# A change to a kernel

A Trainium2 kernel in Tile for eight cores. Each change is traced through the code before it is run; then its result is given, and at the end why.

## The inputs

From the reference program:

~~~python
kernel_name = 'mk_sandwich_d1_jaxref_r8_4fcaf9'
~~~

The reference program's inputs, by name, type and shape, before any split over the cores:

~~~text
L0_attn_x: bfloat16 [32, 256, 128]
L0_attn_in_proj_w: bfloat16 [128, 512]
L0_attn_conv_w: bfloat16 [256, 1, 3]
L0_attn_conv_b: bfloat16 [256]
L0_attn_x_proj_w: bfloat16 [256, 288]
L0_attn_dt_proj_w: bfloat16 [256, 256]
L0_attn_dt_proj_b: bfloat16 [256]
L0_attn_out_proj_w: bfloat16 [256, 128]
L0_attn_A_log: bfloat16 [256, 16]
L0_attn_D_param: bfloat16 [256]
L0_ffn_gate_w: bfloat16 [16, 128]
L0_ffn_Wg: bfloat16 [16, 256, 128]
L0_ffn_Wu: bfloat16 [16, 256, 128]
L0_ffn_Wd: bfloat16 [16, 128, 256]
L0_ffn_Ws_g: bfloat16 [256, 128]
L0_ffn_Ws_u: bfloat16 [256, 128]
L0_ffn_Ws_d: bfloat16 [128, 256]
~~~

## The kernel

This version passes the check below.

~~~python
import numpy as np
import ml_dtypes
from concourse import mybir
import concourse.bass as bass
A = mybir.AluOpType
F = mybir.ActivationFunctionType
X = mybir.AxisListType.X
BF = mybir.dt.bfloat16
F32 = mybir.dt.float32
U32 = mybir.dt.uint32
def input_shard_spec():
    return {"L0_attn_x": (("core_a", "core_b", "hbm"), None, None)}
def kernel(tc, ins, outs):
    nc = tc.nc
    out = outs[0]
    I = {k.replace("L0_attn_", "").replace("L0_ffn_", ""): v for k, v in ins.items()}
    bf = ml_dtypes.bfloat16
    eye = np.eye(128, dtype=np.float32)
    cb_np = np.zeros((128, 128 + 32), np.float32)
    cb_np[:, :128] = eye
    cb_np[:, 128:160] = np.arange(1, 33)[None, :]
    const_b = nc.inline_tensor(cb_np.astype(bf), name="const_b")
    cf_np = np.zeros((128, 128 + 8 + 4 + 4), np.float32)
    cf_np[:, 140:144] = -0.5
    cf_np[:, :128] = eye
    cf_np[:, 128:136] = (np.arange(128)[:, None] % 8 == np.arange(8)[None])
    cf_np[:, 136:140] = (np.arange(128)[:, None] // 32 == np.arange(4)[None])
    const_f = nc.inline_tensor(cf_np, name="const_f")
    with tc.sbuf_pool(name="w", bufs=1) as wp, \
            tc.sbuf_pool(name="a", bufs=2) as ap_, \
            tc.sbuf_pool(name="po", bufs=1) as po, \
            tc.sbuf_pool(name="sc", bufs=3) as sp, \
            tc.psum_pool(name="rep", bufs=2) as prep_, \
            tc.psum_pool(name="yp", bufs=1) as pyp, \
            tc.psum_pool(name="mi", bufs=3) as pm:
        V, S, G, T = nc.vector, nc.scalar, nc.gpsimd, nc.tensor
        xall = wp.tile([128, 8, 128], BF, name="xall")
        xv = I["x"].rearrange("b (p s) d -> p b (s d)", s=2)
        xw = xall[:].rearrange("p (b s) d -> p b (s d)", s=2)
        nc.sync.dma_start(out=xw[:, 0:2], in_=xv[:, 0:2])
        cw = wp.tile([128, 256, 3], BF, name="cw")
        nc.scalar.dma_start(out=cw[:].rearrange("p c k -> p (c k)"),
                          in_=I["conv_w"].rearrange("c o k -> o (c k)").to_broadcast([128, 768]))
        win = wp.tile([128, 512], BF, name="win")
        nc.scalar.dma_start(out=win[:], in_=I["in_proj_w"][:, :])
        alog = wp.tile([128, 2, 16], BF, name="alog")
        nc.sync.dma_start(out=alog[:], in_=I["A_log"].rearrange("(k p) n -> p k n", p=128))
        cb = wp.tile([128, 160], BF, name="cb")
        nc.sync.dma_start(out=cb[:], in_=const_b[:, :])
        cf = wp.tile([128, 144], F32, name="cf")
        nc.scalar.dma_start(out=cf[:], in_=const_f[:, :])
        wx = wp.tile([128, 2, 288], BF, name="wx")
        nc.sync.dma_start(out=wx[:], in_=I["x_proj_w"].rearrange("(k p) n -> p k n", p=128))
        wdt = wp.tile([128, 2, 256], BF, name="wdt")
        nc.sync.dma_start(out=wdt[:], in_=I["dt_proj_w"].rearrange("(k p) n -> p k n", p=128))
        cbr = wp.tile([1, 256], BF, name="cbr")
        nc.scalar.dma_start(out=cbr[:], in_=I["conv_b"].rearrange("(o c) -> o c", o=1))
        vecs = wp.tile([128, 2, 2], BF, name="vecs")
        with nc.allow_non_contiguous_dma(reason="tiny"):
            for i, k in enumerate(("dt_proj_b", "D_param")):
                nc.sync.dma_start(out=vecs[:, i, :], in_=I[k].rearrange("(k p) -> p k", p=128))
        wxT = wp.tile([128, 2, 256], BF, name="wxT")
        nc.sync.dma_start_transpose(out=wxT[:], in_=I["x_proj_w"][:, 0:256])
        nc.sync.dma_start(out=xw[:, 2:4], in_=xv[:, 2:4])
        wob = wp.tile([128, 8, 2, 128], BF, name="wob")
        G.memset(wob[:].rearrange("p a b c -> p (a b c)").bitcast(F32), 0.0)
        wgT = wp.tile([128, 16, 256], BF, name="wgT")
        wuT = wp.tile([128, 16, 256], BF, name="wuT")
        wdT = wp.tile([128, 2, 16, 128], BF, name="wdT")
        wsT = wp.tile([128, 2, 256], BF, name="wsT")
        wsd = wp.tile([128, 2, 128], BF, name="wsd")
        gwT = wp.tile([128, 16], BF, name="gwT")
        def small_loads():
            for j in range(4):
                nc.sync.dma_start(out=wob[32 * j:32 * j + 32, :, j % 2, :],
                                  in_=I["out_proj_w"].rearrange("(g e) m -> g e m", e=8))
            nc.sync.dma_start_transpose(out=gwT[:], in_=I["gate_w"][:, :])
            nc.sync.dma_start_transpose(out=wsT[:, 0, :], in_=I["Ws_g"][:, :])
            nc.sync.dma_start_transpose(out=wsT[:, 1, :], in_=I["Ws_u"][:, :])
            nc.sync.dma_start_transpose(out=wsd[:], in_=I["Ws_d"][:, :])
        def big_load(i, after):
            hf, e0 = i // 3, 8 * (i // 3)
            if i % 3 < 2:
                w_ = (wgT, wuT)[i % 3]
                S.copy(w_[0:1, e0, 0:1], after)
                nc.sync.dma_start_transpose(out=w_[:, e0:e0 + 8].rearrange("p e f -> p (e f)"),
                                            in_=I[("Wg", "Wu")[i % 3]][e0:e0 + 8].rearrange("e f d -> (e f) d"))
            else:
                for k in range(2):
                    S.copy(wdT[0:1, k, e0, 0:1], after)
                for k in range(2):
                    nc.sync.dma_start_transpose(
                        out=wdT[:, k, e0:e0 + 8].rearrange("p e m -> p (e m)"),
                        in_=I["Wd"][e0:e0 + 8].rearrange("e f d -> (e f) d")[:, 128 * k:128 * k + 128])
        idb = cb[:, 0:128]
        iota = cb[:, 128:160]
        idf = cf[:, 0:128]
        mask8 = cf[:, 128:136]
        mask4 = cf[:, 136:140]
        neghalf = cf[:, 140:144]
        blank = wp.tile([128, 512], BF, name="blank")
        V.memset(blank[:], 0.0)
        def spin(dst, n):
            for _ in range(n):
                T.matmul(dst, lhsT=blank[:, 0:128], rhs=blank[:], start=True, stop=True)
        ones = wp.tile([1, 512], BF, name="ones")
        G.memset(ones[:], 1.0)
        ones32 = wp.tile([32, 256], BF, name="ones32")
        G.memset(ones32[:], 1.0)
        NB, TC = 4, 64
        NT = 256 // TC
        das = [wp.tile([128, 8, 2, TC + 1], F32, name=f"da{i}") for i in range(NB)]
        bbs = [wp.tile([128, 8, 2, TC + 1], BF, name=f"bb{i}") for i in range(NB)]
        for i in range(NB):
            G.memset(das[i][:, :, :, 0:1], 0.0)
            G.memset(bbs[i][:, :, :, 0:1], 0.0)
        dscr = [[nc.dram_tensor(f"dscr{hb}{k}", [NT, 8, 16, 2 * TC], BF) for k in range(2)] for hb in range(2)]
        def ln_stats(srcs, n, eps=1e-5):
            st = ap_.tile([128, n, 6], F32, name="st", bufs=4)
            mv = ap_.tile([128, n, 2], F32, name="mv", bufs=4)
            for i, s_ in enumerate(srcs):
                V.bn_stats(out=st[:, i, :], in_=s_)
            for i in range(n):
                V.bn_aggr(out=mv[:, i, :], in_=st[:, i, :])
            rs = ap_.tile([128, n], F32, name="rs", bufs=4)
            V.tensor_scalar(rs[:], mv[:, :, 1], eps, None, A.add)
            G.tensor_tensor(rs[:], rs[:], neghalf[:, :n], A.pow)
            return mv, rs
        def nmr(mv, rs):
            nm = ap_.tile([128, 4], F32, name="nm", bufs=4)
            V.scalar_tensor_tensor(nm[:, :mv.shape[1]], mv[:, :, 0], -1.0, rs[:], A.mult, A.mult)
            return nm
        def norm(dst, src, mv, rs, i, nm=None):
            if nm is not None and i % 2:
                S.activation(dst, src, F.Identity, bias=nm[:, i:i + 1], scale=rs[:, i:i + 1])
            else:
                V.tensor_scalar(dst, src, mv[:, i, 0:1], rs[:, i:i + 1], A.subtract, A.mult)
        def ln1_stats(hb):
            Ds[hb]["ln1"] = ln_stats([xall[:, 4 * hb + j, :] for j in range(4)], 4)
        def ln1(hb):
            D = Ds[hb]
            mv, rs = D["ln1"]
            xn = ap_.tile([128, 4, 128], BF, name="xn")
            xnT = ap_.tile([128, 2, 258], BF, name="xnT")
            G.memset(xnT[:, :, 0:258:257], 0.0)
            ps = pm.tile([128, 4, 128], BF, name="m")
            nm = nmr(mv, rs) if hb else None
            for j in range(4):
                if hb:
                    S.activation(xn[:, j, :], xall[:, 4 + j, :], F.Identity, bias=nm[:, j:j + 1], scale=rs[:, j:j + 1])
                else:
                    norm(xn[:, j, :], xall[:, j, :], mv, rs, j)
                T.transpose(ps[:, j, :], xn[:, j, :], idb)
            S.copy(xnT[:, :, 1:257].rearrange("p b (t s) -> p b s t", s=2), ps[:].rearrange("p (b s) t -> p b s t", b=2))
            D["xnT"] = xnT
            yield
        Ds = [{}, {}]
        aneg = wp.tile([128, 2, 16], F32, name="aneg")
        winh = wp.tile([128, 512], BF, name="winh")
        wk = wp.tile([128, 3, 256], BF, name="wk")
        def prep_conv():
            V.tensor_scalar(aneg[:], alog[:], 75.0, None, A.min)
            S.activation(aneg[:], aneg[:], F.Exp)
            V.tensor_scalar(winh[:], win[:], 0.5, None, A.mult)
            for k in range(3):
                V.tensor_tensor(wk[:, k, :], winh[:, 0:256], cw[:, :, k], A.mult)
            V.tensor_scalar(cbr[:], cbr[:], 0.5, None, A.mult)
        def pre_a(hb, prep=None):
            D = Ds[hb]
            xnT = D["xnT"]
            u = D["u"] = ap_.tile([128, 2, 512], BF, name="u")
            us = []
            for m in range(2):
                ps = pm.tile([128, 512], F32, name="m")
                T.matmul(ps[:], lhsT=cbr[:, 128 * m:128 * m + 128], rhs=ones[:], start=True, stop=False)
                for k in range(3):
                    T.matmul(ps[:], lhsT=wk[:, k, 128 * m:128 * m + 128], rhs=xnT[:, :, k:k + 256],
                             start=False, stop=(k == 2))
                t_ = sp.tile([128, 512], BF, name="t_")
                S.activation(t_[:], ps[:], F.Tanh)
                us.append((t_, ps))
            yield
            if hb:
                yield
            for m in range(2):
                V.scalar_tensor_tensor(u[:, m, :], us[m][0][:], 1.0, us[m][1][:], A.add, A.mult)
            dt_ = D["dt"] = ap_.tile([128, 2, 512], BF, name="dt_")
            for m in range(2):
                ps = pm.tile([128, 512], F32, name="m")
                for k in range(2):
                    T.matmul(ps[:], lhsT=w2[:, k, 128 * m:128 * m + 128], rhs=u[:, k, :], start=(k == 0), stop=(k == 1))
                S.activation(dt_[:, m, :], ps[:], F.Softplus, bias=vf[:, 0, m:m + 1])
            yield
            if hb:
                yield
            bc = [D.setdefault("br", ap_.tile([128, 512], BF, name="br")), D.setdefault("cr", ap_.tile([128, 512], BF, name="cr"))]
            def bcr(s_):
                ps = pm.tile([128, 512], F32, name="m")
                for k in range(2):
                    T.matmul(ps[:], lhsT=wbr[:, k, s_].rearrange("p n e -> p (n e)"), rhs=u[:, k, :],
                             start=(k == 0), stop=(k == 1))
                (V.tensor_copy if hb == 0 else S.copy)(bc[s_][:], ps[:])
            dtu = D["dtu"] = ap_.tile([128, 2, NT, 2, TC], BF, name="dtu")
            for k in range(2):
                V.tensor_tensor(dtu[:, k].rearrange("p h b t -> p b h t"),
                                dt_[:, k, :].rearrange("p (b h t) -> p b h t", b=2, h=NT),
                                u[:, k, :].rearrange("p (b h t) -> p b h t", b=2, h=NT), A.mult)
            if prep:
                prep(0)
            bcr(0)
            if prep:
                prep(1)
            def keep(th):
                for k in range(2):
                    if (hb, th, k) != (0, 0, 0):
                        nc.sync.dma_start(out=dscr[hb][k][th].rearrange("e g t -> g e t"),
                                          in_=dtu[:, k, th].rearrange("p b t -> p (b t)"))
            D["keep"] = keep
            keep(0)
            yield
            bcr(1)
            if hb:
                for th in range(1, NT):
                    keep(th)
            yield
        def pre_g(hb):
            D = Ds[hb]
            gs = D["gs"] = ap_.tile([128, 8, 128], BF, name="gs")
            qs = []
            for q in range(2):
                ps = pm.tile([128, 4, 128], F32, name="m")
                for e in range(4):
                    for j in range(4):
                        T.matmul(ps[32 * j:32 * j + 32, e, :], lhsT=winh[:, 256 + 4 * q + e:512:8],
                                 rhs=D["xnT"][:, j // 2, 1 + j % 2:257 + j % 2:2],
                                 start=True, stop=True, tile_position=(0, 32 * j))
                t_ = sp.tile([128, 4, 128], BF, name="t_")
                S.activation(t_[:], ps[:], F.Tanh)
                qs.append((t_, ps))
            yield
            yield
            for q, (t_, ps) in enumerate(qs):
                V.scalar_tensor_tensor(gs[:, 4 * q:4 * q + 4, :], t_[:], 1.0, ps[:], A.add, A.mult)
        def pre_c(hb):
            D = Ds[hb]
            cbk = D["cbk"] = ap_.tile([128, 8, 512], BF, name="cbk")
            for e in range(8):
                S.activation(cbk[:, e, :], D["cr"][:], F.Copy, scale=mask8[:, e:e + 1])
                if e % 4 == 3:
                    yield
        last_b = [None]
        hh = {}
        def prep(n, part=None):
            hb, th, q = n // 16, n // 4 % 4, n % 4
            D = Ds[hb]
            if q == 0:
                hh[hb, th] = ap_.tile([128, 32, 2, TC + 1], BF, name="h")
            k, g0 = q // 2, 8 * (q % 2)
            da, b_ = das[n % NB], bbs[n % NB]
            def reps(sel, src):
                ps = prep_.tile([128, 8, 2, TC], F32, name="r")
                for i in range(8):
                    T.matmul(ps[:, i], lhsT=sel[:, g0 + i].rearrange("p n e -> p (n e)"), rhs=src, start=True, stop=True)
                return ps
            if part != 1:
                if q % 2 == 0:
                    ur = D["ur", k] = ap_.tile([128, 16, 2, TC], BF, name="urd", bufs=4)
                    if n != 0:
                        nc.sync.dma_start(out=ur[:].rearrange("p g b t -> p g (b t)"),
                                          in_=dscr[hb][k][th:th + 1].to_broadcast([16, 8, 16, 2 * TC]))
                if n < 2:
                    D["up"] = up = reps(selU, D["dtu"][:, k, th])
            if part == 0:
                return
            if n == 1:
                S.copy(D["ur", k][:, g0:g0 + 8], up[:])
            ps = reps(selA[:, k], D["dt"][:, k, :].rearrange("p (b h t) -> p b h t", b=2, h=NT)[:, :, th, :])
            S.activation(da[:, :, :, 1:TC + 1], ps[:], F.Exp)
            if n == 0:
                V.tensor_copy(D["ur", k][:, g0:g0 + 8], D["up"][:])
            urv = D["ur", k][:, g0:g0 + 8]
            brv = D["br"][:].rearrange("p (b h t) -> p b h t", b=2, h=NT)[:, None, :, th, :].to_broadcast([128, 8, 2, TC])
            if th > 0:
                S.copy(b_[:, :, :, 0:1], hh[hb, th - 1][:, 8 * q:8 * q + 8, :, TC:TC + 1])
            elif hb == 1:
                S.copy(b_[:, :, :, 0:1], blank[:, 0:16].rearrange("p (g b o) -> p g b o", b=2, o=1))
            if n in (16, 18, 20):
                D["late", n] = lambda: V.tensor_tensor(b_[:, :, :, 1:TC + 1], urv, brv, A.mult)
            else:
                last_b[0] = (V if n < 2 else G).tensor_tensor(b_[:, :, :, 1:TC + 1], urv, brv, A.mult)
        def run(n):
            hb, th, q = n // 16, n // 4 % 4, n % 4
            if ("late", n) in Ds[hb]:
                Ds[hb]["late", n]()
            V.tensor_tensor_scan(hh[hb, th][:, 8 * q:8 * q + 8].rearrange("p g b t -> p (g b t)"),
                                 das[n % NB][:].rearrange("p g b t -> p (g b t)"),
                                 bbs[n % NB][:].rearrange("p g b t -> p (g b t)"), 0.0, A.mult, A.add)
        vf = wp.tile([128, 2, 2], F32, name="vf")
        anb = wp.tile([128, 2, 16], BF, name="anb")
        idv = idb.rearrange("p (g e) -> p g e", e=8)
        selU = wp.tile([128, 16, 16, 8], BF, name="selU")
        selA = wp.tile([128, 2, 16, 16, 8], BF, name="selA")
        selD = wp.tile([128, 2, 8, 32], BF, name="selD")
        wbr = wp.tile([128, 2, 2, 16, 8], BF, name="wbr")
        w2 = wp.tile([128, 2, 256], BF, name="w2")
        G.memset(selD[:], 0.0)
        def prep_w():
            V.tensor_scalar(anb[:], aneg[:], -1.0, None, A.mult)
            G.tensor_copy(selU[:, 0:8], idv[:, 0:8, None, :].to_broadcast([128, 8, 16, 8]))
            for k in range(2):
                for g in range(0, 16, 8):
                    G.tensor_tensor(selA[:, k, g:g + 8], idv[:, g:g + 8, None, :].to_broadcast([128, 8, 16, 8]),
                                    anb[:, k, None, :, None].to_broadcast([128, 8, 16, 8]), A.mult)
                    if k == g == 0:
                        G.tensor_copy(selU[:, 8:16], idv[:, 8:16, None, :].to_broadcast([128, 8, 16, 8]))
            ps = pm.tile([128, 2, 256], F32, name="m")
            for m in range(2):
                for k in range(2):
                    T.matmul(ps[:, m, :], lhsT=wxT[:, k, 128 * m:128 * m + 128], rhs=wdt[:, k, :],
                             start=(k == 0), stop=(k == 1))
            V.tensor_copy(w2[:], ps[:])
            for k in range(2):
                V.tensor_copy(wbr[:, k], wx[:, k, 256:288].rearrange("p (s n) -> p s n", s=2)[:, :, :, None]
                              .to_broadcast([128, 2, 16, 8]))
            V.tensor_copy(vf[:], vecs[:])
            for k in range(2):
                V.tensor_scalar(selD[:, k, :, 16 * k:16 * k + 16], idb.rearrange("p (g e) -> p e g", e=8),
                                vf[:, 1, k:k + 1], None, A.mult)
        def contract(hb, th):
            D, h = Ds[hb], hh[hb, th]
            cbk, u = D["cbk"], D["u"]
            R = TC // 2
            if th == 0:
                D["gy"] = po.tile([128, 8, NT, R], BF, name="gy")
            y = pyp.tile([128, R, 8], F32, name="y")
            for e in range(8):
                for k in range(2):
                    for j in range(4):
                        c = 256 * (j // 2) + TC * th + j % 2
                        T.matmul(y[32 * j:32 * j + 32, :, e], lhsT=selD[:, k, e, :],
                                 rhs=u[:, k, c:c + TC - 1:2], start=(e == 0 and k == 0), stop=False,
                                 tile_position=(0, 32 * j), skip_group_check=True)
            if (hb, th) == (1, 3):
                yield
            for r in range(R):
                if r == R // 2:
                    yield
                for j in range(4):
                    b, t = j // 2, 2 * r + j % 2
                    T.matmul(y[32 * j:32 * j + 32, r, :], lhsT=h[:, :, b, 1 + t],
                             rhs=cbk[:, :, 256 * b + TC * th + t], start=False, stop=True,
                             tile_position=(0, 32 * j), skip_group_check=True)
            yield
            yield
            V.tensor_tensor(D["gy"][:, :, th, :], y[:].rearrange("p t e -> p e t"),
                            D["gs"][:, :, R * th:R * th + R], A.mult)
        def post(hb):
            D = Ds[hb]
            def PS(shape, dt=F32, big=False):
                return prep_.tile(shape, dt, name="r") if hb and big else pm.tile(shape, dt, name="m")
            def PT(name, shape, dt=BF, bufs=2):
                return po.tile(shape, dt, name=name, bufs=bufs)
            gy = D["gy"]
            if hb:
                os_ = [prep_.tile([128, 2, 512], F32, name="r") for _ in range(2)]
                oj = [os_[j // 2][:, j % 2, 0:128] for j in range(4)]
                for e in range(8):
                    for j in range(4):
                        T.matmul(oj[j], lhsT=gy[32 * j:32 * j + 32, e].rearrange("p h t -> p (h t)"),
                                 rhs=wob[32 * j:32 * j + 32, e, j % 2, :], start=(e == 0), stop=(e == 7),
                                 tile_position=(32 * j, 0))
            else:
                os_ = [pm.tile([128, 2, 128], F32, name="m") for _ in range(2)]
                oj = [os_[j // 2][:, j % 2, :] for j in range(4)]
                for e in range(8):
                    for i in range(2):
                        T.matmul(os_[i][:].rearrange("p j m -> p (j m)"),
                                 lhsT=gy[64 * i:64 * i + 64, e].rearrange("p h t -> p (h t)"),
                                 rhs=wob[64 * i:64 * i + 64, e].rearrange("p j m -> p (j m)"),
                                 start=(e == 0), stop=(e == 7), tile_position=(64 * i, 0))
            yield
            yield
            groups = ((0, 1), (2, 3)) if hb else ((0, 1, 2, 3),)
            x1 = PT("x1", [128, 4, 128], F32)
            xm = PT("xm", [128, 4, 128], F32)
            xn = PT("xn2", [128, 4, 128])
            xT = PT("xT2", [128, 4, 128])
            ps = PS([128, 4, 128], BF)
            st1 = [ln_stats([oj[j] for j in gr], len(gr)) for gr in groups]
            yield
            st2 = []
            for gr, (mv, rs) in zip(groups, st1):
                nm = nmr(mv, rs)
                for i, j in enumerate(gr):
                    if i % 2 == 0:
                        V.tensor_scalar(xm[:, j, :], xall[:, 4 * hb + j, :], nm[:, i:i + 1], None, A.add)
                    else:
                        S.activation(xm[:, j, :], xall[:, 4 * hb + j, :], F.Identity, bias=nm[:, i:i + 1])
                for i, j in enumerate(gr):
                    V.scalar_tensor_tensor(x1[:, j, :], oj[j], rs[:, i:i + 1], xm[:, j, :], A.mult, A.add)
                st2.append(ln_stats([x1[:, j, :] for j in gr], len(gr)))
            yield
            for gr, (mv, rs) in zip(groups, st2):
                nm = nmr(mv, rs)
                for i, j in enumerate(gr):
                    if hb:
                        norm(xn[:, j, :], x1[:, j, :], mv, rs, i, nm)
                    else:
                        S.activation(xn[:, j, :], x1[:, j, :], F.Identity, bias=nm[:, i:i + 1], scale=rs[:, i:i + 1])
                for j in gr[::2] + gr[1::2]:
                    T.transpose(ps[:, j, :], xn[:, j, :], idb)
            S.copy(xT[:], ps[:])
            lg = PS([128, 4, 16])
            for j in range(4):
                T.matmul(lg[:, j, :], lhsT=xT[:, j, :], rhs=gwT[:], start=True, stop=True)
            yield
            yield
            mx = PT("mx", [128, 4], F32)
            V.tensor_reduce(mx[:], lg[:], axis=X, op=A.max)
            sc = PT("sc", [128, 4, 16], F32)
            V.tensor_tensor(sc[:], lg[:], mx[:, :, None].to_broadcast([128, 4, 16]), A.subtract)
            S.activation(sc[:], sc[:], F.Exp)
            hsh = PT("hsh", [128, 2, 512])
            sh = []
            def shared():
                for f in range(2):
                    pg = PS([128, 512], F32, True)
                    pu = PS([128, 512])
                    for i, p_ in ((0, pg), (1, pu)):
                        T.matmul(p_[:], lhsT=wsT[:, i, 128 * f:128 * f + 128], rhs=xT[:].rearrange("p j t -> p (j t)"),
                                 start=True, stop=True)
                    ge = sp.tile([128, 512], BF, name="ge")
                    up = sp.tile([128, 512], BF, name="t_")
                    S.activation(ge[:], pg[:], F.Gelu)
                    S.copy(up[:], pu[:])
                    sh.append((ge, up))
                if hb:
                    shared2()
            def shared2():
                for f, (ge, up) in enumerate(sh):
                    (G if hb else V).tensor_tensor(hsh[:, f, :], ge[:], up[:], A.mult)
            yield
            sm = PT("sm", [128, 4], F32)
            V.tensor_reduce(sm[:], sc[:], axis=X, op=A.add)
            V.reciprocal(sm[:], sm[:])
            scr = PT("scr", [128, 2, 2, 16], F32)
            V.tensor_tensor(scr[:].rearrange("p s b e -> p b s e"), sc[:].rearrange("p (b s) e -> p b s e", b=2),
                            sm[:].rearrange("p (b s) -> p b s", b=2)[:, :, :, None].to_broadcast([128, 2, 2, 16]), A.mult)
            cur = PS([32, 128, 2])
            for s_ in range(2):
                T.transpose(cur[:, :, s_], scr[:, s_].rearrange("p b e -> p (b e)"), idf)
            cur = cur[:].rearrange("p t s -> p (t s)")
            scb = PT("scb", [128, 2, 2, 16])
            S.copy(scb[:], scr[:])
            if hb:
                yield
                shared()
            yield
            for r in range(4):
                m8 = PT("m8", [32, 8], F32)
                V.max(m8[:], cur)
                nx = PT("tk", [32, 256], F32)
                V.match_replace(nx[:], m8[:], cur, -1.0)
                cur = nx[:]
            pick = PT("tk", [32, 256], F32)
            V.tensor_scalar(pick[:], cur, 0.0, None, A.is_lt)
            pos = PT("tk", [32, 256], F32)
            V.tensor_tensor_scan(pos[:], ones32[:], pick[:], 0.0, A.mult, A.add)
            slot = PT("slot", [32, 256], BF)
            V.tensor_tensor(slot[:], pos[:], pick[:], A.mult)
            ps = PS([128, 2, 2, 16], BF)
            for s_ in range(2):
                T.transpose(ps[:, s_].rearrange("p b e -> p (b e)"), slot[:, s_:256:2], idb[:32, :32])
            yield
            slt = PT("slt", [128, 2, 2, 16])
            V.tensor_copy(slt[:], ps[:])
            P = PT("P", [128, 2, 2, 16, 32], bufs=1)
            xg = PT("xg", [128, 16, 2, 32], bufs=1)
            pt = PT("pt", [128, 8, 2, 128], bufs=1)
            gps = []
            def turn(b):
                ps = PS([128, 4, 2, 128], BF, True)
                for eg in range(4):
                    for s_ in range(2):
                        T.transpose(ps[:, eg, s_, :], P[:, b, s_, 4 * eg:4 * eg + 4].rearrange("p e c -> p (e c)"), idb)
                return ps
            tps = []
            for b in range(2):
                V.tensor_tensor(P[:, b], slt[:, :, b, :, None].to_broadcast([128, 2, 16, 32]),
                                iota[:, None, None, :].to_broadcast([128, 2, 16, 32]), A.is_equal)
                ps = PS([128, 512])
                for s_ in range(2):
                    T.matmul(ps[:], lhsT=xn[:, 2 * b + s_, :], rhs=P[:, b, s_].rearrange("p e c -> p (e c)"),
                             start=(s_ == 0), stop=(s_ == 1))
                gps.append(ps)
            if hb:
                tps.append(turn(0))
                yield
            for b in range(2):
                (S.copy if b == 0 or not hb else V.tensor_copy)(xg[:, :, b, :], gps[b][:].rearrange("p (e c) -> p e c", c=32))
            fo = pyp.tile([128, 4, 128], F32, name="y") if hb else None
            if not hb:
                shared()
                yield
            def fo_shared():
                for j in range(4):
                    for f in range(2):
                        T.matmul(fo[:, j, :], lhsT=hsh[:, f, 128 * j:128 * j + 128], rhs=wsd[:, f, :],
                                 start=(f == 0 and j == 0), stop=False, skip_group_check=True)
            wps = [None]
            def weigh():
                wps = PS([128, 8, 4])
                for b in range(2):
                    for eg in range(4):
                        for s_ in range(2):
                            T.matmul(wps[:, 4 * b + eg, :], lhsT=P[:, b, s_, 4 * eg:4 * eg + 4].rearrange("p e c -> p (e c)"),
                                     rhs=scb[:, s_, b, 4 * eg:4 * eg + 4], start=(s_ == 0), stop=(s_ == 1))
                wm = PT("wm", [128, 8, 4], F32)
                V.tensor_tensor(wm[:], wps[:], mask4[:, None, :].to_broadcast([128, 8, 4]), A.mult)
                iw = PT("iw", [128, 8], F32)
                V.tensor_reduce(iw[:], wm[:], axis=X, op=A.add)
                return iw
            hs = PT("hs", [128, 16, 2, 64], bufs=1)
            gu = {}
            def stage(eg):
                pg = PS([128, 4, 2, 64], F32, True) if eg < 3 or hb else prep_.tile([128, 4, 2, 64], F32, name="r")
                pu = PS([128, 4, 2, 64]) if eg < 3 or hb else prep_.tile([128, 4, 2, 64], F32, name="r")
                for w_, p_ in ((wgT, pg), (wuT, pu)):
                    for e4 in range(4):
                        for f in range(2):
                            T.matmul(p_[:, e4, f, :], lhsT=w_[:, 4 * eg + e4, 128 * f:128 * f + 128],
                                     rhs=xg[:, 4 * eg + e4].rearrange("p b c -> p (b c)"), start=True, stop=True)
                ge = sp.tile([128, 4, 2, 64], BF, name="ge")
                S.activation(ge[:], pg[:], F.Gelu)
                gu[eg] = ge, pu
            def mulhs(eg):
                ge, pu = gu[eg]
                V.tensor_tensor(hs[:, 4 * eg:4 * eg + 4], ge[:], pu[:], A.mult)
            if hb:
                yield
                stage(0)
                S.copy(pt[:, 0:4], tps[0][:])
                mulhs(0)
                stage(1)
                mulhs(1)
                stage(2)
                S.copy(pt[:, 4:8], turn(1)[:])
                iw = weigh()
                fo_shared()
                mulhs(2)
                stage(3)
                mulhs(3)
            else:
                stage(0)
                S.copy(pt[:, 0:4], turn(0)[:])
                yield
                shared2()
                mulhs(0)
                yield
                stage(1)
                yield
                mulhs(1)
                stage(2)
                stage(3)
                S.activation(PT("warm", [128, 1], F32)[:], blank[:, 0:1], F.Exp)
                yield
                mulhs(2)
                S.copy(pt[:, 4:8], turn(1)[:])
                yield
                mulhs(3)
                iw = weigh()
            eo = PT("eo", [128, 8, 128], bufs=1)
            eps = [PS([128, 4, 128]) for b in range(2)]
            for eg in range(4):
                for b in range(2):
                    for f in range(2):
                        for e4 in range(4):
                            T.matmul(eps[b][32 * e4:32 * e4 + 32, eg, :], lhsT=hs[:, 4 * eg + e4, f, 32 * b:32 * b + 32],
                                     rhs=wdT[:, f, 4 * eg + e4, :], start=(f == 0), stop=(f == 1),
                                     tile_position=(0, 32 * e4), skip_group_check=True)
            yield
            for b in range(2):
                if hb and b:
                    for eg in range(4):
                        if eg < 3:
                            S.activation(eo[:, 4 + eg, :], eps[b][:, eg, :], F.Copy, scale=iw[:, 4 + eg:5 + eg])
                        else:
                            V.tensor_scalar(eo[:, 4 + eg, :], eps[b][:, eg, :], iw[:, 4 + eg:5 + eg], None, A.mult)
                elif hb:
                    V.tensor_tensor(eo[:, 4 * b:4 * b + 4, :], eps[b][:],
                                    iw[:, 4 * b:4 * b + 4, None].to_broadcast([128, 4, 128]), A.mult)
                else:
                    for eg in range(4):
                        S.activation(eo[:, 4 * b + eg, :], eps[b][:, eg, :], F.Copy, scale=iw[:, 4 * b + eg:4 * b + eg + 1])
            if not hb:
                yield
                fo = PS([128, 4, 128])
                fo_shared()
            for j in range(4):
                for eg in range(4):
                    T.matmul(fo[:, j, :], lhsT=pt[:, 4 * (j // 2) + eg, j % 2, :],
                             rhs=eo[:, 4 * (j // 2) + eg, :], start=False, stop=(eg == 3), skip_group_check=True)
            yield
            st3 = [ln_stats([fo[:, j, :] for j in gr], len(gr)) for gr in groups]
            yield
            mine = D["mine"] = PT("mine", [128, 4, 128])
            xm = PT("xm", [128, 4, 128], F32)
            for gr, (mv, rs) in zip(groups, st3):
                nm = nmr(mv, rs)
                for i, j in enumerate(gr):
                    if i % 2 == 0:
                        S.activation(xm[:, j, :], x1[:, j, :], F.Identity, bias=nm[:, i:i + 1])
                    else:
                        V.tensor_scalar(xm[:, j, :], x1[:, j, :], nm[:, i:i + 1], None, A.add)
                for i, j in (list(enumerate(gr))[1::2] + list(enumerate(gr))[::2]):
                    V.scalar_tensor_tensor(mine[:, j, :], fo[:, j, :], rs[:, i:i + 1], xm[:, j, :], A.mult, A.add)
        def send(hb, mine):
            every = [ap_.tile([128, 8, 256], BF, name="urd", bufs=4) for b in range(2)]
            ov = out.rearrange("(r b) (p s) d -> p r b (s d)", r=8, s=2)
            with tc.collective(replica_groups=[list(range(8))], shared_outs=[e_[:] for e_ in every], sems=2) as cc:
                for b in range(2):
                    cc.remote_dma_broadcast_einops(every[b][:], mine[:, 2 * b:2 * b + 2].rearrange("p j m -> p (j m)"),
                                                   remote_sem=cc.sems[b], repeat="R p f -> S p R f")
                for b in range(2):
                    cc.wait_inc(cc.sems[b], 16, acquire=[every[b][:]])
            for b in range(2):
                (nc.scalar if b and hb else nc.sync).dma_start(out=ov[:, :, 2 * hb + b], in_=every[b][:])
        def go(*gens):
            for g_ in gens:
                for _ in g_:
                    pass
        def chain(*fs):
            for f_ in fs:
                g_ = f_()
                if g_ is not None:
                    yield from g_
        def cc(hb, th):
            return lambda: contract(hb, th)
        EN = {mybir.EngineType.DVE, mybir.EngineType.PE, mybir.EngineType.Activation}
        with tc.manual_schedule(engines=EN):
            spin(pm.tile([128, 512], F32, name="m")[:], 15)
            ln1_stats(0)
            prep_conv()
            go(ln1(0))
            prep_w()
            pa = pre_a(0, lambda p=0: prep(0, p))
            next(pa), next(pa)
            ln1_stats(1)
            next(pa)
            def go_on():
                go(pa)
            run(0)
            prep(1)
            go_on()
            prep(2)
            prep(3)
            for th in range(1, NT):
                Ds[0]["keep"](th)
            prep(4)
            side = {}
            def at(n, g_):
                side.setdefault(n, []).append(g_)
            at(0, pre_c(0))
            at(1, chain(small_loads))
            at(2, pre_g(0))
            at(4, contract(0, 0))
            at(3, ln1(1))
            for i, n in enumerate((4, 5, 6, 18, 19, 20)):
                at(n, chain(lambda i=i, n=n: big_load(i, Ds[n // 16]["cr"][0:1, i:i + 1])))
            at(6, pre_a(1))
            at(8, contract(0, 1))
            at(12, contract(0, 2))
            at(12, pre_g(1))
            at(13, pre_c(1))
            p0 = chain(cc(0, 3), lambda: post(0))
            at(15, p0)
            at(20, contract(1, 0))
            at(24, contract(1, 1))
            at(27, contract(1, 2))
            B = chain(cc(1, 3), lambda: post(1))
            live = []
            FREEZE = 29
            for n in range(32):
                if n:
                    run(n)
                if n and n + NB < 32:
                    prep(n + NB)
                live += side.pop(n, [])
                if n == 31:
                    next(B)
                live = [g_ for g_ in live if (g_ is p0 and n >= FREEZE) or next(g_, live) is not live]
            tc.hold_ready_signals([list(range(8))], last_b[0].ins)
            live = [g_ for g_ in live if g_ is not p0]
            go(*live)
            for c in "BBBABABBBABABBBAABBABABASBBBB":
                if c == "S":
                    send(0, Ds[0]["mine"])
                else:
                    next(B if c == "B" else p0, None)
            go(p0, B)
            send(1, Ds[1]["mine"])
~~~

## The check

Each version is built for the chip and then run in the instruction-level simulator with its race detector on. The run must end, and the outputs must be finite and agree with the reference within bounds. A version can fail by a data race, a semaphore race, a deadlock, NaN or inf, wrong values, a read of memory that it has not written, or a refusal by the build. The simulator fills memory that was never written with NaN and refuses most reads of bytes that still belong to an earlier tile. Tile gives a tile its slot at its first write; tiles of one tag take their slots in the order in which the code first writes them, while other ready work may be reordered; a deadlock over slots is found when the kernel is built. The race detector takes semaphore waits and drains, with what follows from them, as order. Queue order serves between TensorE's matmuls and transposes, except in the row-tile case below; on another engine it does not order a compute instruction's write after an earlier compute instruction's read, whatever the distance. It also counts as data races, when nothing orders them, two engines on one PSUM bank and 32-partition quadrant, reads included; two matmuls from different row tiles of one tiling mode into one bank and quadrant; and two Pool instructions in which different Q7 cores both read or both write the same 16 partitions, the cores being counted from each operand's start partition. A wait on an engine's compute instruction covers its earlier compute instructions. Most reads of SBUF or PSUM bytes last written under another tensor's name are refused, padding included.

## Change 1, to the kernel above

~~~diff
--- before.py
+++ after.py
@@ -182,6 +182,7 @@
             yield
             if hb:
                 yield
+                yield
             for m in range(2):
                 V.scalar_tensor_tensor(u[:, m, :], us[m][0][:], 1.0, us[m][1][:], A.add, A.mult)
             dt_ = D["dt"] = ap_.tile([128, 2, 512], BF, name="dt_")
@@ -352,6 +353,8 @@
                              tile_position=(0, 32 * j), skip_group_check=True)
             yield
             yield
+            if (hb, th) == (1, 2):
+                yield
             V.tensor_tensor(D["gy"][:, :, th, :], y[:].rearrange("p t e -> p e t"),
                             D["gs"][:, :, R * th:R * th + R], A.mult)
         def post(hb):
@@ -409,7 +412,13 @@
                         S.activation(xn[:, j, :], x1[:, j, :], F.Identity, bias=nm[:, i:i + 1], scale=rs[:, i:i + 1])
                 for j in gr[::2] + gr[1::2]:
                     T.transpose(ps[:, j, :], xn[:, j, :], idb)
-            S.copy(xT[:], ps[:])
+                if hb and gr[0] == 0:
+                    S.copy(xT[:, 0:2], ps[:, 0:2])
+            if hb:
+                yield
+                V.tensor_copy(xT[:, 2:4], ps[:, 2:4])
+            else:
+                S.copy(xT[:], ps[:])
             lg = PS([128, 4, 16])
             for j in range(4):
                 T.matmul(lg[:, j, :], lhsT=xT[:, j, :], rhs=gwT[:], start=True, stop=True)
@@ -486,7 +495,7 @@
                 return ps
             tps = []
             for b in range(2):
-                V.tensor_tensor(P[:, b], slt[:, :, b, :, None].to_broadcast([128, 2, 16, 32]),
+                (V if hb else G).tensor_tensor(P[:, b], slt[:, :, b, :, None].to_broadcast([128, 2, 16, 32]),
                                 iota[:, None, None, :].to_broadcast([128, 2, 16, 32]), A.is_equal)
                 ps = PS([128, 512])
                 for s_ in range(2):
@@ -565,9 +574,9 @@
                 S.activation(PT("warm", [128, 1], F32)[:], blank[:, 0:1], F.Exp)
                 yield
                 mulhs(2)
+                yield
+                mulhs(3)
                 S.copy(pt[:, 4:8], turn(1)[:])
-                yield
-                mulhs(3)
                 iw = weigh()
             eo = PT("eo", [128, 8, 128], bufs=1)
             eps = [PS([128, 4, 128]) for b in range(2)]
@@ -667,7 +676,7 @@
             at(3, ln1(1))
             for i, n in enumerate((4, 5, 6, 18, 19, 20)):
                 at(n, chain(lambda i=i, n=n: big_load(i, Ds[n // 16]["cr"][0:1, i:i + 1])))
-            at(6, pre_a(1))
+            at(5, pre_a(1))
             at(8, contract(0, 1))
             at(12, contract(0, 2))
             at(12, pre_g(1))
@@ -686,13 +695,12 @@
                 if n and n + NB < 32:
                     prep(n + NB)
                 live += side.pop(n, [])
-                if n == 31:
-                    next(B)
                 live = [g_ for g_ in live if (g_ is p0 and n >= FREEZE) or next(g_, live) is not live]
+            next(B)
             tc.hold_ready_signals([list(range(8))], last_b[0].ins)
             live = [g_ for g_ in live if g_ is not p0]
             go(*live)
-            for c in "BBBABABBBABABBBAABBABABASBBBB":
+            for c in "BBBABABBBABABBBBAABBABABASBBBB":
                 if c == "S":
                     send(0, Ds[0]["mine"])
                 else:
~~~

### Trace

1. The diff, hunk by hunk.
 - `pre_a(1)`: one more `yield` between the tanh and `u`. Two "m" tiles and two "t_" tiles stay held across it.
 - `contract(1, 2)`: one more `yield` before the `gy` product. The "y" tile (one slot) is held one trip longer.
 - `post(1)`: `xT` is filled by `S.copy` for 0:2 inside the group loop, then, after a new `yield`, by `V.tensor_copy` for 2:4. Tile `ps` (tag "m", BF, 1 KiB, one bank).
 - `P` of half 0 is now written by `G`.
 - `post(0)`: `turn(1)` moves from before a yield to after `mulhs(3)`. It takes one "m" tile.
 - `at(5, pre_a(1))` replaces 6.
 - `next(B)` moves from inside trip 31 to after the loop. The string gains one B.

2. PSUM budget: tag "r" has 2 slots of 4 KiB (4 banks), "y" 1 bank, "m" 3 banks: 8 banks in all, as before.

3. `pre_a(1)`: does the longer hold starve "m"? Step by step: n=5 matmuls and tanh, n=6 and n=7 empty, n=8 `u` and `dt_`, n=9 empty, n=10 `bcr(0)` and `keep(0)`, n=11 `bcr(1)`. Before the change the matmuls came at n=6, but `u` also at n=8, so `prep(16)` at n=12 still finds `dt`, `dtu` and `br`. Its input `xnT` is set by `ln1(1)` at n=3. `pre_g(0)` takes two "m" tiles at n=2 and its products read them at n=4. `ln1(1)` takes one at n=3 and `S.copy` reads it there. So three slots are free at n=5, and no other generator takes an "m" tile in n=5..7, since `prep` uses "r" and `contract` "y". Of "t_" (three slots), the two of `pre_g(0)` are free at n=4. The move is paid for by the yield.

4. `contract(1, 2)` and `next(B)`: "y" has one slot. The trips are n=27 first half, n=28 second half, n=29 empty, n=30 the new yield, n=31 the V product, after which the generator ends. `contract(1, 3)` first writes "y" in its first step. Had `next(B)` stayed before the live step of trip 31, PE would have been handed a write waiting for a V read that is issued later. It now stands after the loop, so the V product comes first. Is `h` ready? (1,2) uses runs 24..27, and (1,3) touches `h` only from B's second step on, after run 31. The two edits belong together, and the slot order holds.

5. Steps of p0. Counting from n=15, fourteen trips end at n=28: `contract(0,3)` takes three and finishes in the fourth, and trip fourteen does `stage(0)` and `turn(0)`. The rest: s15 `shared2`, `mulhs(0)`; s16 `stage(1)`; s17 `mulhs(1)`, stages 2 and 3; s18 `mulhs(2)`; s19 `mulhs(3)`, `turn(1)`, `weigh`, `eps`; s20 `eo`; s21 `fo`; s22 `st3`; s23 `mine`. That is nine, and the string has nine A before S, so `Ds[0]["mine"]` exists at `send(0, ...)`.

6. Steps of B with the new yield: b1 by `next(B)`; b5 `gy` and `os_`; b7 `st1`; b8 `x1`; b9 transposes; b10 V copy and `lg`; b12 `mx`, `sc`; b13 `cur`; b14 `shared`; b15 the top-k; b16 `P`, `gps`; b17 `xg`; b18 stages and `eps`; b19 `eo` and `fo`; b20 `st3`; b21 `mine`. The string gives: b2 b3 b4 s15 b5 s16 b6 b7 b8 s17 b9 s18 b10 b11 b12 b13 s19 s20 b14 b15 s21 b16 s22 b17 s23 S b18..b21. The extra B absorbs the extra yield.

7. "m" and "r" slots along that order.
 - s15 frees `pu` of stage 0, so no "m" tile is held.
 - b5 takes both "r"; b8's last read of `oj` frees them. s17's stage 3 takes both "r" afterwards, in order.
 - s16 holds one `pu`, freed at the start of s17; s17 leaves `pu` of stage 2 in "m".
 - b9: `ps` joins it, two held. The new hold of `ps` runs over s18, which now takes no "m" tile and frees `pu` 2.
 - b10: the V copy frees `ps`; `lg` takes one, freed in b12. b13: `cur` takes one, kept to b15.
 - s19: `cur`, `turn(1)` and `wps` make three. `eps[0]` and `eps[1]` need the two slots that `S.copy(pt[:, 4:8], ...)` and the `wm` product free. Neither reader waits on later PE work.
 - s20 reads both `eps`, then b14 takes two "m" and two "r". Stage 3's "r" tiles were freed by the gelu in s17 and `mulhs(3)` in s19.
 - b15 frees `cur` and holds the slot-number tile; s21 adds `fo`; b16 reads the slot numbers and takes two `gps`: three in all. b17 and s23 free them before b18.
 No first write stands ahead of the read that frees its slot.

8. Single-slot SBUF tags: `P` of half 1 is written in b16; the last readers of half 0's `P` are `turn(1)` and `weigh` in s19. `pt` is rewritten in b18 and read for half 0 in s21. `xg` is rewritten in b17, last read in s17. The move of `turn(1)` to s19 stays ahead of b16, so it closes.

9. The bank under `xT`: could `S.copy(xT[:, 0:2], ps[:, 0:2])` read while PE transposes columns 2 and 3 into the same bank? The Trainium skill's PSUM page says any two engines on one bank and quadrant collide, whatever the columns. Both accesses name one tile, however, and Tile serializes a same-bank pair of two engines within a tensor. The order is therefore transposes 0 and 1, S copy, transposes 2 and 3, V copy. Does that make a cycle with manual queue order? S issues the norm of j=1, the copy, then the norm of j=3; the copy needs only transposes 0 and 1, whose inputs come from V (j=0) and the earlier S norm. No cycle. All four columns of `xT` are written before `lg` and `shared` read them; for half 0 the `else` still copies all.

10. `P` on `G`: `slt`, `iota` and `P` all lie in SBUF, so the rule that GpSimd cannot touch PSUM is met. The free dims are 2, 16, 32 with broadcasts, the same rank as the `selA` products on `G`. Whether `is_equal` has any restriction on this engine the Trainium skill does not say; it lists no refusal of comparisons. Values 0..32 are exact in bf16. Every operand starts at partition 0, so each Q7 core meets only its own 16 partitions. V's `slt` precedes by a tracked dependency, and the gather matmul follows by one. `G` is outside `EN`, so its instruction is placed when ready; its input needs nothing that comes later. It is traced after `last_b` of `prep(31)` in the same trip, so that handle is unchanged.

11. Could the moved copy of `pt[:, 4:8]` reach `fo` late? s21 reads `pt` after s19 in program order, and the dependency is tracked. Closed.

12. Weighing: the yields, the string and the starting trips agree, and no slot wait points forward. The riskiest access is the S read of `ps` beside PE transposes in one bank, closed by Tile's ordering inside one tile; next is the comparison on `G`, for which no printed rule stands in the way. The forecast is that this version passes.

Verdict before the run: it passes the check (chance of passing: 87 in 100).

### Result

The version was refused by the build.

~~~text
AssertionError: tensor_tensor on nc.gpsimd: is_equal with in0 dt.bfloat16, in1 dt.bfloat16 and out dt.bfloat16 has no Pool-engine datapath: with a floating-point out the Pool engine runs only pow, or add, subtract and mult on floating-point inputs (neuron-cc: NCC_IBIR766 "the Pool engine only supports pow/add/subtract/mult for float TensorTensor", or NCC_IXCG966 / NCC_IXCG083 when in0 is a 32- or 64-bit integer); use nc.vector.tensor_tensor
~~~

## Trying a fix

The build refuses `is_equal` in a GpSimd `tensor_tensor` with bfloat16 inputs and output. The line is the write of `P`: in `post(0)`, `(V if hb else G)` selects `G`, while `slt`, `iota` and `P` are all bfloat16. With a floating-point output that engine accepts only `pow`, or add, subtract and mult on floating-point inputs. Step 10 settled memory and core placement, but left the comparison open. The repair here can compare on an engine that has the operation in `tensor_tensor`. The message names `nc.vector.tensor_tensor`, which half 1 already uses with the same operands, so only the engine choice goes back. The other printed `G.tensor_tensor` calls use `A.pow` or `A.mult`, including `selA`, the `bbs` products and half 1 of `hsh`; they need no change.

~~~diff
--- before.py
+++ after.py
@@ -496,5 +496,5 @@
             tps = []
             for b in range(2):
-                (V if hb else G).tensor_tensor(P[:, b], slt[:, :, b, :, None].to_broadcast([128, 2, 16, 32]),
+                V.tensor_tensor(P[:, b], slt[:, :, b, :, None].to_broadcast([128, 2, 16, 32]),
                                 iota[:, None, None, :].to_broadcast([128, 2, 16, 32]), A.is_equal)
                 ps = PS([128, 512])
~~~

The comparison runs on VectorE as in the passing kernel, behind the V copy into `slt` and ahead of the gather matmuls. No tile is added. The remaining moves could hide a second fault: around s19 the live `cur`, `turn(1)` and `wps` fill the three "m" slots, but the copy and the `wm` product free slots for both `eps`. B's added step and `next(B)` also agree. A missed cross-engine wait remains the main risk, and a small one. Chance of passing: 90 in 100.

The patched version passed the check.

The run confirms that the build accepts `P` compared on `V`, and that the change's remaining edits pass together; no hunk was tested alone, and the patched version was not run on a chip. The patch cures the fault and adds no order beyond that of the kernel before the change. It gives up one part, the move of half 0's comparison to `G`. No other printed place needs mending.

## Why change 1 failed

The rule that decides the case comes from the build's message: a Pool `tensor_tensor` with a floating-point output has a datapath for a short list of arithmetic operations, and a comparison is outside it. While `P` stays bfloat16, memory space and core placement cannot make it legal. Before the change the comparison of both halves was written as `V.tensor_tensor`, so the Pool rule never applied to it.

On a chip. The build refuses this version, so no program exists and nothing reaches a chip.

The trace in hindsight. Step 10 went wrong. It examined the right instruction for memory, rank, Q7 cores and dependencies, then took the absence of a listed refusal as permission for `is_equal`. Its comparison with "the `selA` products on `G`" covered rank only; the operation there is `A.mult`.

The printed code gave a warning: each other `G.tensor_tensor` uses `A.mult` or `A.pow`, while before the change both comparisons, `A.is_equal` and the `A.is_lt` of `pick`, stood on `V`. That is a hint, not proof; the engine's rule settles it.

Step 12 named the comparison on `G` as the second risk, behind the `xT` copy, but dismissed it because "no printed rule stands in the way". The deciding steps 4, 7 and 9 hold for the order of "y", the PSUM slots and the bank under `xT`; the patched version keeps those edits and passes.

To carry over. When an edit moves a `tensor_tensor` to the Pool engine, check its operation and dtypes against what that engine runs: with a floating-point output, only pow, or add, subtract and mult on floating-point inputs.
